# A change to a kernel

A Trainium2 kernel in raw Bass. Each change is traced through the code before it is run; then its result is given, and at the end why.

## The inputs

The reference program's inputs, by name, type and shape:

~~~text
L0_attn_x: float32 [4, 1024, 256]
L0_attn_w_q: float32 [256, 256]
L0_attn_w_k: float32 [256, 64]
L0_attn_w_v: float32 [256, 64]
L0_attn_w_o: float32 [256, 256]
L0_attn_attn_norm_w: float32 [256]
L0_attn_moe_norm_w: float32 [256]
L0_attn_gate_w: float32 [256, 8]
L0_attn_w1: float32 [8, 256, 128]
L0_attn_w3: float32 [8, 256, 128]
L0_attn_w2: float32 [8, 128, 256]
L0_ffn_gate_w: float32 [704, 256]
L0_ffn_up_w: float32 [704, 256]
L0_ffn_down_w: float32 [256, 704]
L0_ffn_gate_s: float32 [704]
L0_ffn_up_s: float32 [704]
L0_ffn_down_s: float32 [256]
~~~

## The kernel

This version passes the check below. Parts that the changes do not touch are left out, as marked.

~~~python
from contextlib import ExitStack
import numpy as np
import concourse.bass as bass
from concourse import mybir
P = 128
F32 = mybir.dt.float32
F32R = mybir.dt.float32r
BF16 = mybir.dt.bfloat16
ALU = mybir.AluOpType
ACT = mybir.ActivationFunctionType
AX_X = mybir.AxisListType.X
B, L, D = 4, 1024, 256
NH, NKV, HD = 16, 4, 16
NE, INTER = 8, 128
FI = 704
EPS = 1e-5
SCALE = HD ** -0.5
ROPE_BASE = 10000.0
TILES = L // P
CH = 512
CHUNKS = L // CH
CT = CH // P
KD = D // P
FM = -(-FI // P)
FIP = FM * P
GH = NH // NKV
QK = (NH + NKV) * HD
QKV = QK + NKV * HD
NEG = -1e30
# ... lines 30 to 33 left out
VW = 32
# ... lines 35 to 42 left out
def attention_plan():
# ... lines 44 to 46 left out
    for g in range(NKV):
        for c in range(CHUNKS):
            steps = (c + 1) * CT
            ahead = [("max", g + 1, c, u) for u in range(len(smax_units(c)))] if g + 1 < NKV else []
            for kt in range(steps):
# ... lines 52 to 65 left out
                lo, hi = len(ahead) * kt // steps, len(ahead) * (kt + 1) // steps
# ... lines 67 to 70 left out
NORM_JOBS = 4
# ... lines 72 to 86 left out
EARLY_FROM, EARLY = 6, 6
def early_steps(plan, j):
    lead = [s for s in plan if s[0] != "score"][:next(n for n, s in enumerate(plan) if s[0] == "score")]
    part = lead[EARLY * (j - EARLY_FROM):EARLY * (j - EARLY_FROM + 1)] if j >= EARLY_FROM else []
# ... lines 91 to 104 left out
class Count:
    def __init__(self, sem, per, base=0):
        self.sem, self.per, self.base = sem, per, base
    def at(self, b, k):
        return b * self.per + (k + self.base)
def build(nc, x, w_q, w_k, w_v, w_o, attn_w, moe_w, gate_w, w1, w3, w2,
# ... lines 111 to 128 left out
    with ctx:
        def sb(name, shape, dt):
            return ctx.enter_context(nc.sbuf_tensor(name, shape, dt))
        def sem(name):
            return ctx.enter_context(nc.semaphore(name))
        def count(name, per, base=0):
            return Count(sem(name), per, base)
        def pair(name, shape):
            return [sb(name + "_hi", shape, F32R), sb(name + "_lo", shape, F32R)]
        wqkv = pair("wqkv", [P, KD, QKV])
        wo = pair("wo", [P, KD, D])
        wg1 = pair("wg1", [P, KD, NE, INTER])
        wu3 = pair("wu3", [P, KD, NE, INTER])
        wd2 = pair("wd2", [P, NE, D])
        wgate = pair("wgate", [P, KD, P])
        fgate = pair("fgate", [P, KD, FIP])
        fup = pair("fup", [P, KD, FIP])
        fdown = pair("fdown", [P, FM, D])
        scale_g = sb("scale_g", [P, FM], F32)
        scale_u = sb("scale_u", [P, FM], F32)
        norm_a = sb("norm_a", [P, KD], F32)
        norm_m = sb("norm_m", [P, KD], F32)
        ident = sb("ident", [P, P], F32)
        identb = sb("identb", [P, P], BF16)
        causal = sb("causal", [P, P], BF16)
        pick = sb("pick", [P, NE, P], BF16)
        cos_t = sb("cos_t", [P, TILES, HD], F32)
        sin_t = sb("sin_t", [P, TILES, HD], F32)
        ramp = sb("ramp", [P, CT, NE], F32)
        half_neg = sb("half_neg", [P, 8], F32)
        xr = sb("xr", [P, 4, D], F32)
        st6 = sb("st6", [P, 4, 6], F32)
        mv = sb("mv", [P, TILES, 2], F32)
        rstd = sb("rstd", [P, TILES], F32)
        nmr = sb("nmr", [P, TILES], F32)
# ... lines 164 to 166 left out
        gsil = sb("gsil", [P, TILES, D], F32)
        vt = sb("vt", [P, TILES, NKV, VW], F32)
# ... lines 169 to 177 left out
        rt = sb("rt", [P, 8, CT, NE], F32)
        rs = sb("rs", [P, 10, CT], F32)
        cpart = sb("cpart", [P, CT, 3, NE], BF16)
        cT = sb("cT", [P, CHUNKS, CH], BF16)
        def shared(*stages):
            made, sizes = [], []
            for stage in stages:
                with ExitStack() as here:
                    got, size = [], 0
                    for name, shape, dt in stage:
                        got.append(here.enter_context(nc.sbuf_tensor(name, shape, dt)))
                        size += int(np.prod(shape[1:])) * (2 if dt == BF16 else 4)
                made.append(got)
                sizes.append(size)
            ctx.enter_context(nc.sbuf_tensor("hold_" + stages[0][0][0], [P, max(sizes)], mybir.dt.uint8))
            return made
        ((stage_w,), (qs, ks), (aoT_hi, aoT_lo, x1, hm, lgT, sgm, gu_hi, gu_lo)) = shared(
            [("stage_w", [P, 4, 2048], F32)],
            [("qs", [P, NH, L], BF16), ("ks", [P, NKV, L], BF16)],
            [("aoT_hi", [P, KD, CH], F32R), ("aoT_lo", [P, KD, CH], F32R), ("x1", [P, TILES, D], F32),
             ("hm", [P, CT, D], F32), ("lgT", [NE, CHUNKS, CH], F32), ("sgm", [P, 2, CH], F32),
             ("gu_hi", [P, 3, CH], F32R), ("gu_lo", [P, 3, CH], F32R)])
        ((pexp,), (xn, sgf, hd_hi, hd_lo)) = shared(
            [("pexp", [P, 4, 2, CH], F32)],
            [("xn", [P, CT, D], F32), ("sgf", [P, 2, CH], F32),
# ... lines 203 to 206 left out
        ((ao, ot), (qk, ra, rb, parts)) = shared(
            [("ao", [P, TILES, D], F32), ("ot", [P, 2, CH], F32)],
            [("qk", [P, 2, QK], F32), ("ra", [P, 2, QK], F32), ("rb", [P, 2, QK], F32),
             ("parts", [P, 2, 3, QK], BF16)])
        aoT, gu, hd, hmT = [aoT_hi, aoT_lo], [gu_hi, gu_lo], [hd_hi, hd_lo], [hmT_hi, hmT_lo]
        ps_spare = ctx.enter_context(nc.psum_tensor("ps_spare", [P, 2, 512], F32))
        ps_main = ctx.enter_context(nc.psum_tensor("ps_main", [P, 4, 512], F32))
# ... lines 214 to 226 stand in the diff
        ratt_done = count("ratt_done", CHUNKS, CHUNKS)
        xt_ps = count("xt_ps", NORM_JOBS, NORM_JOBS)
        xhi_done = count("xhi_done", NORM_JOBS, NORM_JOBS)
        xlo_done = count("xlo_done", NORM_JOBS, NORM_JOBS)
        qkv_ps = count("qkv_ps", TILES)
# ... lines 232 to 238 left out
        fg_ps = count("fg_ps", CHUNKS * FM)
        fu_ps = count("fu_ps", CHUNKS * FM)
        fsil_done = count("fsil_done", CHUNKS * FM)
        fh_done = count("fh_done", CHUNKS * FM)
        fhi_done = count("fhi_done", CHUNKS * FM)
        flo_done = count("flo_done", CHUNKS * FM)
        fd_ps = count("fd_ps", CHUNKS * FM)
# ... lines 246 to 276 left out
        N_EX = CHUNKS * NE
# ... lines 278 to 287 left out
        fin_done = count("fin_done", 2 * CHUNKS, 1)
        out_sem = count("out_sem", 16 * 2 * CHUNKS, 1)
# ... lines 290 to 293 left out
        x_v = x.rearrange("b (t p) d -> b p t d", p=P)
        out_v = out.rearrange("b (t p) d -> b p t d", p=P)
        staged = [
            ("wqkv", wqkv, KD * QKV, "norm_a"),
            ("fgate", fgate, KD * FIP, None),
            ("fup", fup, KD * FIP, None),
            ("fdown", fdown, FM * D, "down"),
            ("wo", wo, KD * D, None),
            ("wgate", wgate, KD * P, "norm_m"),
            ("wg1", wg1, KD * NE * INTER, "norm_m"),
            ("wu3", wu3, KD * NE * INTER, "norm_m"),
            ("wd2", wd2, NE * D, None),
        ]
        LOADS = {"wqkv": 3, "fgate": 1, "fup": 1, "fdown": 3, "wo": 1, "wgate": 1,
                 "wg1": KD, "wu3": KD, "wd2": 1}
        SLOT_OF = {name: n % 4 for n, (name, *_) in enumerate(staged)}
        ds_b = ao[:, 0, :]
        def landed(name):
            n = [s[0] for s in staged].index(name)
            return 16 * sum(LOADS[staged[m][0]] for m in range(n % 4, n + 1, 4))
        def flat(t):
            return t[:, :, :].rearrange("p a b -> p (a b)") if len(t.shape) == 3 else \
                t[:, :, :, :].rearrange("p a b c -> p (a b c)")
        def turned(half, src):
            views = []
            for k in range(KD):
# ... lines 320 to 330 stand in the diff
        def wait_apart(eng, sem, value):
            if not isinstance(value, int):
                value = eng.to_reg(value)
                eng.wait_ge(consts, 1)
            eng.wait_ge(sem, value)
# ... lines 336 to 363 stand in the diff
                    v = s.rearrange("p (k n) -> p k n", k=KD)
                    sp.dma_start(v[:, :, 0:NH * HD], w_q.rearrange("(k p) n -> p k n", p=P)).then_inc(i, 16)
# ... lines 366 to 377 stand in the diff
                    sp.dma_start(ds_b, fd_s.rearrange("(a n) -> a n", a=1).to_broadcast([P, D])).then_inc(i, 16)
# ... lines 379 to 385 stand in the diff
                    w = w1 if name == "wg1" else w3
                    v = s.rearrange("p (k e n) -> p k e n", k=KD, e=NE)
                    for k in range(KD):
                        sp.dma_start(v[:, k, :, :], w[:, k * P:(k + 1) * P, :].rearrange("e p n -> p e n")).then_inc(i, 16)
                else:
                    sp.dma_start(s.rearrange("p (e n) -> p e n", e=NE), w2.rearrange("e p n -> p e n")).then_inc(i, 16)
            def load_x(b, n, last):
                if n < 4:
                    wait_apart(sp, fin_done.sem, fin_done.at(b, 0))
                    wait_apart(sp, x_used.sem, x_used.at(b, 0))
                elif n < 2 * TILES + 4:
                    wait_apart(sp, x_used.sem, x_used.at(b, n - 3))
                else:
                    wait_apart(sp, fin_done.sem, fin_done.at(b, (n - 2 * TILES - 4) // 2 + 1))
                ahead = 1 if TILES <= n < 2 * TILES and not last else 0
                i = n % TILES
                sp.dma_start(xr[:, n % 4, :], x_v[b + ahead, :, i, :] if isinstance(b, int) else
                             x_v[bass.ds(b + ahead, 1), :, i, :].rearrange("a p d -> (a p) d"))\
                    .then_inc(x_in[n % 4].sem, 16)
            def body(b, last):
                for n in range(4):
                    load_x(b, n, last)
                sp.wait_ge(w_lo_done, len(staged))
                wait_apart(sp, fin_done.sem, fin_done.at(b, 0))
                wait_apart(sp, out_sem.sem, out_sem.at(b, 0))
                for c in range(CHUNKS):
                    wait_apart(sp, parts_out.sem, parts_out.at(b, (c + 1) * CT))
                    for a in range(2):
                        for t, (qp, kp) in enumerate(TERMS):
                            r, x = slice(t * HD, (t + 1) * HD), slice(c * CH, (c + 1) * CH)
                            row = kp % 2 * NKV * HD
                            if a == 0:
                                sp.dma_start(ks[r, :, x], qkT[row:row + NKV * HD, 6 + kp // 2, x])\
# ... lines 419 to 421 left out
                for s in plan:
                    if s[0] == "mrow":
                        _, g, c = s
# ... lines 425 to 429 left out
                for i in range(0, TILES, 2):
                    wait_apart(sp, fin_done.sem, fin_done.at(b, i // 2 + 1))
# ... lines 432 to 435 left out
                        out_v[bass.ds(b, 1), :, i:i + 2, :].rearrange("a p t d -> (a p) t d")
                    sp.dma_start(dst, x1[:, i:i + 2, :]).then_inc(out_sem.sem, 16)
            with sp.Fori(0, B - 1) as b:
                body(b, False)
            body(B - 1, True)
# ... lines 441 to 474 stand in the diff
                link(nc.gpsimd.tensor_scalar(ptmp[:, 0:CT], mv[:, t, 1], EPS, None, ALU.add))
                link(nc.gpsimd.tensor_tensor(rstd[:, t], ptmp[:, 0:CT], half_neg[:, 0:CT], ALU.pow))
                link(nc.gpsimd.tensor_tensor(nmr[:, t], mv[:, t, 0], rstd[:, t], ALU.mult))
                nc.gpsimd.tensor_scalar(nmr[:, t], nmr[:, t], -1.0, None, ALU.mult).then_inc(rstd_done.sem, 1)
                link(nc.gpsimd.tensor_tensor(ptmp[:, 4:8], rstd[:, t], rstd[:, t], ALU.mult))
                link(nc.gpsimd.tensor_tensor(ptmp[:, 4:8], ptmp[:, 4:8], mv[:, t, 1], ALU.mult))
                link(nc.gpsimd.tensor_scalar(ptmp[:, 4:8], ptmp[:, 4:8], EPS, None, ALU.add))
                nc.gpsimd.tensor_tensor(ratt[:, t], ptmp[:, 4:8], half_neg[:, 0:CT], ALU.pow)\
# ... lines 483 to 492 stand in the diff
                    k[0] += 1
                    ins.then_inc(pchain, 1)
                    wait_apart(pool, pchain, b * PCHAIN + k[0])
                def rope(i):
                    pool.wait_ge(qkv_out.sem, qkv_out.at(b, i + 1))
                    if i >= 2:
                        pool.wait_ge(parts_done.sem, parts_done.at(b, i - 1))
                    cos = cos_t[:, i, :].rearrange("p (a r h) -> p a r h", a=1, h=1)
                    for o, s in zip(blocks(ra[:, i % 2, :]), blocks(qk[:, i % 2, :])):
                        last = nc.gpsimd.tensor_tensor(o, s, cos.to_broadcast(list(o.shape)), ALU.mult)
                    last.then_inc(ra_done.sem, 1)
                def pool_side(steps):
                    for kind, *at in steps:
                        if kind == "hm":
                            c, = at
                            pool.wait_ge(st2_done.sem, st2_done.at(b, c + 1))
                            link(nc.gpsimd.tensor_tensor(ptmp2[:, c, :], mv2[:, c, :, 0], mv2[:, c, :, 0], ALU.mult))
# ... lines 510 to 513 left out
                        elif kind == "stats":
                            factors(b, at[0], link)
                def ones_below_k():
                    pool.wait_ge(w_lo_done, len(staged))
                    pool.wait_ge(fin_done.sem, fin_done.at(b, 0))
                    wait_apart(pool, out_sem.sem, out_sem.at(b, 0))
# ... lines 520 to 523 left out
                for j in range(CHUNKS * FM):
# ... lines 525 to 532 left out
                    nc.gpsimd.tensor_tensor(hd_lo[:, j % 2, :], sgf[:, j % 2, :], hd_hi[:, j % 2, :].bitcast(F32),
                                            ALU.subtract).then_inc(flo_done.sem, 1)
                d = 0
                for s in late:
                    pool_side([s])
                    if s[0] == "score" and s[3] >= s[2] * CT:
                        for pr in range(2):
# ... lines 540 to 542 left out
                            nc.gpsimd.affine_select(out=v, in_=v, compare_op=ALU.is_ge, fill=0.0, base=0,
                                                    pattern=[[0, 2], [1, P]], channel_multiplier=-1)\
                                .then_inc(tri_done.sem, 1)
                            d += 1
                for n in range(N_EX):
# ... lines 548 to 551 left out
                    nc.gpsimd.tensor_tensor(gu_lo[:, n % 3, :], sgm[:, n % 2, :], gu_hi[:, n % 3, :].bitcast(F32),
                                            ALU.subtract).then_inc(mlo_done.sem, 1)
# ... lines 554 to 556 left out
                body(b)
        @block.scalar
        def _(act):
            def take_norm(b, q, bank):
                c, k = divmod(q, KD)
# ... lines 562 to 582 stand in the diff
                    act.wait_ge(qkv_ps.sem, qkv_ps.at(b, i + 1))
                    if i >= 2:
                        act.wait_ge(ra_done.sem, ra_done.at(b, i - 1))
                        act.wait_ge(rb_done.sem, rb_done.at(b, i - 1))
                    if i == 0:
                        act.wait_ge(ratt_done.sem, ratt_done.at(b, 0))
                    nc.scalar.activation(qk[:, i % 2, :], ps_spare[:, 0, 0:QK], ACT.Copy, scale=ratt[:, i:i + 1])
                    nc.scalar.activation(vt[:, i, :, 0:HD],
                                         ps_spare[:, 0, QK:QKV].rearrange("p (h e) -> p h e", e=HD),
                                         ACT.Copy, scale=ratt[:, i:i + 1]).then_inc(qkv_out.sem, 1)
                def take_parts(i):
# ... lines 594 to 596 left out
                    nc.scalar.activation(qkT[:, 0:7, t], v[:, 0:7, :], ACT.Copy)
                    nc.scalar.activation(qkT[0:NKV * HD, 7, t], v[0:NKV * HD, 7, :], ACT.Copy)\
                        .then_inc(parts_out.sem, 1)
                def ffn_tail(c):
                    act.wait_ge(fd_ps.sem, fd_ps.at(b, (c + 1) * FM))
                    nc.scalar.activation(gsil[:, c * CT:(c + 1) * CT, :].rearrange("p t d -> p (t d)"),
# ... lines 603 to 606 left out
                for j in range(CHUNKS * FM):
                    c, m = divmod(j, FM)
# ... lines 609 to 615 left out
                    nc.scalar.activation(sgf[:, j % 2, :], ps_main[:, j % 2, :], ACT.Silu, scale=scale_g[:, m:m + 1])\
# ... lines 617 to 626 left out
                    nc.scalar.activation(hd_hi[:, j % 2, :], sgf[:, j % 2, :], ACT.Copy).then_inc(fhi_done.sem, 1)
                ffn_tail(CHUNKS - 1)
                def act_side(steps):
                    for kind, *at in steps:
# ... lines 631 to 637 left out
                        elif kind == "hmt":
                            c, k = at
                            act.wait_ge(hmt_ps.sem, hmt_ps.at(b, c * KD + k + 1))
                            nc.scalar.activation(hmT[0][:, k, c * CH:(c + 1) * CH], ps_spare[:, side_bank(c, k), :],
                                                 ACT.Copy).then_inc(hmhi_done.sem, 1)
                        elif kind == "lg":
                            c, = at
                            act.wait_ge(lg_ps.sem, lg_ps.at(b, c + 1))
                            nc.scalar.activation(lgT[:, c, :], ps_spare[0:NE, side_bank(c, 0), :], ACT.Copy)\
# ... lines 647 to 651 left out
                        elif kind == "ct_out":
                            c, = at
                            act.wait_ge(ct_ps.sem, ct_ps.at(b, c + 1))
                            nc.scalar.activation(cT[0:3 * NE, c, :],
                                                 ps_spare[0:3 * NE, side_bank(c, 0), :].bitcast(BF16)[:, 0:CH], ACT.Copy)\
                                .then_inc(ct_done.sem, 1)
                        elif kind == "xt":
                            take_norm(b, at[0], 1)
                for s in late:
                    act_side([s])
                    if s[0] == "score":
                        _, g, c, kt = s
                        q0 = max(0, kt - c * CT) * P
                        w = CH - q0
                        for pr in range(2):
# ... lines 667 to 670 left out
                            nc.scalar.activation(pexp[:, n % 4, :, 0:w], ps_main[:, 2 * pr:2 * pr + 2, 0:w], ACT.Exp,
                                                 scale=SCALE).then_inc(exp_done.sem, 1)
                    if s[0] == "value" and s[3] == (s[2] + 1) * CT - 1:
                        _, g, c, kt = s
# ... lines 675 to 678 left out
                        nc.scalar.activation(ot[:, h % 2, :], ps_acc[:, h % 2, :], ACT.Copy).then_inc(ot_done.sem, 1)
                for n in range(N_EX):
# ... lines 681 to 687 left out
                    if n >= 3:
                        act.wait_ge(md_ps.sem, md_ps.at(b, n - 2))
                    nc.scalar.activation(gu_hi[:, n % 3, :], sgm[:, n % 2, :], ACT.Copy).then_inc(mhi_done.sem, 1)
                    act_side(BESIDE_EXPERTS.get((n, "b"), []))
            with act.Fori(0, B) as b:
# ... lines 693 to 713 stand in the diff
                t = slice(c * CH, (c + 1) * CH)
                dve.wait_ge(xhi_done.sem, xhi_done.at(b, q + 1))
                nc.vector.tensor_tensor(xnT[1][:, k, t], ps_spare[:, bank, :], xnT[0][:, k, t].bitcast(F32),
                                        ALU.subtract).then_inc(xlo_done.sem, 1)
            linked = [0]
            def link(ins, wait):
# ... lines 720 to 757 stand in the diff
                    k[0] += 1
                    ins.then_inc(dchain, 1)
                    if wait:
                        wait(dve, dchain, b * DCHAIN + k[0])
                    else:
                        dve.wait_ge(dchain, b * DCHAIN + k[0])
                def got_x(n):
                    dve.wait_ge(x_in[n % 4].sem, x_in[n % 4].at(b, 16 * (n // 4 + 1)))
                def rope(i):
# ... lines 767 to 769 left out
                    for n, s in pair:
                        sn = sin_t[:, n, :].rearrange("p (a e two h) -> p a e two h", a=1, two=2, h=1)
                        dve.wait_ge(qkv_out.sem, qkv_out.at(b, n + 1))
                        for dst, src in zip(blocks(rb[:, s, :]), blocks(qk[:, s, :])):
                            dst, src = (v.rearrange("p a (e two) h -> p a e two h", two=2) for v in (dst, src))
                            for o in range(2):
                                d = dst[:, :, :, o, :]
                                last = nc.vector.tensor_tensor(d, src[:, :, :, 1 - o, :],
                                                               sn[:, :, :, o, :].to_broadcast(list(d.shape)), ALU.mult)
# ... lines 779 to 789 left out
                    for n, s in pair:
                        last = nc.vector.tensor_tensor(rb[:, s, :], ra[:, s, :], parts[:, s, 0, :], ALU.subtract)
# ... lines 792 to 795 left out
                    for n, s in pair:
                        nc.vector.tensor_tensor(parts[:, s, 2, :], rb[:, s, :], parts[:, s, 1, :], ALU.subtract)\
                            .then_inc(parts_done.sem, 1)
                def spare_step(s):
                    if s[0] == "max":
                        _, g, c, u = s
# ... lines 802 to 822 left out
                    elif s[0] == "mrow":
                        _, g, c = s
# ... lines 825 to 830 left out
                    elif s[0] == "turn":
                        _, g, c = s
                        dve.wait_ge(max_ps.sem, max_ps.at(b, spare[s] + 1))
                        src = ps_spare[:, bank_of(s), :].rearrange("p (t j e) -> p t j e", t=CT, j=GH)
# ... lines 835 to 843 left out
                for j in range(CHUNKS * FM):
# ... lines 845 to 851 left out
                    nc.vector.scalar_tensor_tensor(out=sgf[:, j % 2, :], in0=ps_main[:, 2 + j % 2, :],
                                                   scalar=scale_u[:, m:m + 1], in1=sgf[:, j % 2, :],
                                                   op0=ALU.mult, op1=ALU.mult).then_inc(fh_done.sem, 1)
# ... lines 855 to 858 left out
                def route(c, part):
# ... lines 860 to 869 left out
                    elif part == 1:
# ... lines 871 to 874 left out
                        nc.vector.tensor_tensor(rs[:, 4, :], rs[:, 2, :], rs[:, 0, :], ALU.subtract).then_inc(d_done.sem, 1)
# ... lines 876 to 880 left out
                    elif part == 3:
# ... lines 882 to 891 left out
                        link(nc.vector.tensor_tensor(rt[:, 0], rt[:, 7], cpart[:, :, 0, :], ALU.subtract))
                        link(nc.vector.tensor_copy(cpart[:, :, 1, :], rt[:, 0]))
                        nc.vector.tensor_tensor(cpart[:, :, 2, :], rt[:, 0], cpart[:, :, 1, :], ALU.subtract)\
                            .then_inc(cp_done.sem, 1)
                def add_moe(c):
                    dve.wait_ge(md_ps.sem, md_ps.at(b, (c + 1) * NE))
# ... lines 898 to 902 left out
                def finish(c, u):
# ... lines 904 to 907 left out
                    link(nc.vector.tensor_tensor(v, v, gsil[:, i:i + 2, :].rearrange("p t d -> p (t d)"), ALU.mult))
                    n = 2 * TILES + i
                    got_x(n)
                    got_x(n + 1)
                    nc.vector.tensor_tensor(v, v, xr[:, n % 4:n % 4 + 2, :].rearrange("p t d -> p (t d)"), ALU.add)\
                        .then_inc(fin_done.sem, 1)
                def dve_side(steps):
                    for kind, *at in steps:
                        if kind == "ao":
                            c, k = at
                            dve.wait_ge(aohi_done.sem, aohi_done.at(b, c * KD + k + 1))
                            nc.vector.tensor_tensor(aoT[1][:, k, :], ps_spare[:, side_bank(c, k), :],
                                                    aoT[0][:, k, :].bitcast(F32), ALU.subtract)\
# ... lines 921 to 923 left out
                        elif kind == "hm":
# ... lines 925 to 928 left out
                            for t in range(CT):
                                last = nc.vector.tensor_scalar(hm[:, t, :], x1[:, c * CT + t, :], r2[:, c, t:t + 1],
                                                               None, ALU.mult)
                            last.then_inc(hm_done.sem, 1)
                        elif kind == "hmt":
# ... lines 934 to 936 left out
                            nc.vector.tensor_tensor(hmT[1][:, k, t], ps_spare[:, side_bank(c, k), :],
                                                    hmT[0][:, k, t].bitcast(F32), ALU.subtract)\
                                .then_inc(hmlo_done.sem, 1)
                        elif kind == "route":
                            route(*at)
# ... lines 942 to 948 stand in the diff
                            norm_low(b, at[0], 1)
                        elif kind == "add":
                            add_moe(at[0])
                        elif kind == "finish":
                            finish(*at)
                def residual(c, u):
                    i = c * CT + 2 * u
                    for n in (i, i + 1):
                        got_x(n)
                        nc.vector.tensor_scalar(x1[:, n, :], xr[:, n % 4, :], rstd[:, n:n + 1], nmr[:, n:n + 1],
                                                ALU.mult, ALU.add).then_inc(x_used.sem, 1)
                    dve.wait_ge(x_used.sem, x_used.at(b, i + 2))
# ... lines 961 to 964 left out
                    nc.vector.bn_stats(st6[:, 2 * u, :], x1[:, i, :])
                    last = nc.vector.bn_stats(st6[:, 2 * u + 1, :], x1[:, i + 1, :])
                    if u:
                        link(last, wait_apart)
                        for t in range(CT):
                            last = nc.vector.bn_aggr(mv2[:, c, t, :], st6[:, t, :])
# ... lines 971 to 974 left out
                for n in range(N_EX):
# ... lines 976 to 979 left out
                    nc.vector.tensor_tensor(sgm[:, s, :], ps_main[:, 2 + s, :], sgm[:, s, :], ALU.mult)\
# ... lines 981 to 983 left out
                    nc.vector.tensor_tensor(sgm[:, s, :], ps_spare[:, 0, :], sgm[:, s, :], ALU.mult)\
# ... lines 985 to 993 left out
        def _(pe):
            def three(out_ap, a, bb, a_sel, b_sel, ks, first=True, last=True):
                todo = [(k, x, y) for k in ks for x, y in ((0, 0), (0, 1), (1, 0))]
                for n, (k, x, y) in enumerate(todo):
# ... lines 998 to 1000 left out
            def turn_norm(b, q, bank):
                c, k = divmod(q, KD)
                pe.wait_ge(x_used.sem, x_used.at(b, TILES + (c + 1) * CT))
                for t in range(CT):
# ... lines 1005 to 1015 stand in the diff
                    if i == 0:
                        pe.wait_ge(xlo_done.sem, xlo_done.at(b, 0))
                    else:
                        pe.wait_ge(qkv_out.sem, qkv_out.at(b, i))
                    three(ps_spare[:, 0, 0:QKV], xnT, wqkv, lambda t, k: t[:, k, i * P:(i + 1) * P],
                          lambda t, k: t[:, k, :], range(KD)).then_inc(qkv_ps.sem, 1)
                def turn_parts(i):
# ... lines 1023 to 1026 left out
                    for p in range(3):
                        for h in range(2):
                            nc.tensor.transpose(o[:, (2 * p + h) * P:(2 * p + h + 1) * P],
                                                parts[:, i % 2, p, h * P:(h + 1) * P], identb[:, :])
                        row = p % 2 * NKV * HD
                        last = nc.tensor.transpose(o[row:row + NKV * HD, (6 + p // 2) * P:(7 + p // 2) * P],
                                                   parts[:, i % 2, p, NH * HD:QK], identb[:, :])
# ... lines 1034 to 1041 left out
                def spare_step(s):
                    if s[0] == "max":
                        _, g, c, u = s
# ... lines 1045 to 1050 left out
                        for n, j in enumerate(heads):
# ... lines 1052 to 1056 left out
                            if diag:
                                ins = nc.tensor.matmul(o[:, kn - P:kn], identb[:, :], causal[:, :], start=False,
                                                       stop=True, skip_group_check=True)
                        ins.then_inc(max_ps.sem, 1)
                    elif s[0] == "mrow":
                        _, g, c = s
# ... lines 1063 to 1065 left out
                        for t in range(CT):
                            ins = nc.tensor.transpose(o[:, t * P:(t + 1) * P],
                                                      mpart[:, c, t, :, :].rearrange("p n j -> p (n j)"), identb[:, :])
                        ins.then_inc(max_ps.sem, 1)
                    elif s[0] == "turn":
                        _, g, c = s
# ... lines 1072 to 1078 left out
                def pe_side(steps):
                    for kind, *at in steps:
                        if kind == "ao":
                            c, k = at
                            if c == 0:
                                pe.wait_ge(max_used.sem, max_used.at(b, N_SPARE - 1))
                                if k == 0:
                                    pe.wait_ge(w_lo_done, len(staged))
# ... lines 1087 to 1144 left out
                def down(j, between):
# ... lines 1146 to 1161 left out
                for j in range(CHUNKS * FM):
# ... lines 1163 to 1167 left out
                    three(ps_main[:, j % 2, :], fgate, xnT, w_of, x_of, range(KD)).then_inc(fg_ps.sem, 1)
# ... lines 1169 to 1176 left out
                    three(ps_main[:, 2 + j % 2, :], fup, xnT, w_of, x_of, range(KD)).then_inc(fu_ps.sem, 1)
# ... lines 1178 to 1184 left out
                for s in [m for seg in segments(late) for m in micro_steps(seg)]:
                    if s[0] == "score":
                        _, g, c, kt, pr = s
# ... lines 1188 to 1196 left out
                        elif n == 0:
                            pe.wait_ge(fh_done.sem, fh_done.at(b, CHUNKS * FM))
# ... lines 1199 to 1204 left out
                    elif s[0] == "value":
                        _, g, c, kt, pr = s
# ... lines 1207 to 1228 left out
                def gate(n):
                    c, e = divmod(n, NE)
                    if n == 0:
                        pe.wait_ge(w_lo_done, len(staged))
# ... lines 1233 to 1287 left out
def rope_tables():
    half = HD // 2
# ... lines 1290 to 1293 left out
def kernel(**inputs):
# ... lines 1295 to 1300 left out
    for name in _INS:
# ... lines 1302 to 1304 left out
        args.append(nc.dram_tensor(f"in_{name}_dram", a.shape, _mybir.dt.from_np(a.dtype), kind="ExternalInput").ap())
    for name, a in zip(("cos", "sin"), rope_tables()):
        arrays[f"in_{name}_dram"] = a
        args.append(nc.dram_tensor(f"in_{name}_dram", a.shape, _mybir.dt.from_np(a.dtype), kind="ExternalInput").ap())
# ... lines 1309 to 1312 left out
~~~

## The check

Each version is built for the chip and then run in the instruction-level simulator with its race detector on. The run must end, and the outputs must be finite and agree with the reference within bounds. A version can fail by a data race, a semaphore race, a deadlock, NaN or inf, wrong values, a read of memory that it has not written, or a refusal by the build. The simulator fills memory that was never written with NaN and refuses most reads of bytes that still belong to an earlier tile.

## Change 1, to the kernel above

~~~diff
--- before.py
+++ after.py
@@ -214,13 +214,14 @@
         ps_acc = ctx.enter_context(nc.psum_tensor("ps_acc", [P, 2, 512], F32))
         w_in = [sem(f"w_in{i}") for i in range(4)]
         norm_in = sem("norm_in")
+        x_second = [sem(f"x_second{i}") for i in range(4)]
         small_in = sem("small_in")
         w_scaled = sem("w_scaled")
         w_hi_done = sem("w_hi_done")
         w_lo_done = sem("w_lo_done")
         consts = sem("consts")
         pchain0 = sem("pchain0")
-        x_in = [count(f"x_in{i}", 16 * 3 * TILES // 4, 16 * TILES // 4) for i in range(4)]
+        x_in = [count(f"x_in{i}", 16 * 3 * TILES // 4, 16) for i in range(4)]
         x_used = count("x_used", 2 * TILES, TILES)
         st_done = count("st_done", CHUNKS, CHUNKS)
         rstd_done = count("rstd_done", CHUNKS, CHUNKS)
@@ -320,11 +321,19 @@
                 i, o = src[:, k * QKV:(k + 1) * QKV], half[:, k, :]
                 for a in range(2):
                     c = slice(a * P, (a + 1) * P)
-                    views.append((o[:, c].rearrange("p (r h) -> p r h", r=HD), i[:, c].rearrange("p (h r) -> p r h", r=HD)))
+                    views.append((o[:, c].rearrange("p (r h) -> p r h", r=HD), i[:, c].rearrange("p (h r) -> p r h", r=HD), k))
                 c = slice(NH * HD, QK)
-                views.append((o[:, c].rearrange("p (r h) -> p r h", r=HD), i[:, c].rearrange("p (h r) -> p r h", r=HD)))
-                views.append((o[:, QK:QKV], i[:, QK:QKV]))
+                views.append((o[:, c].rearrange("p (r h) -> p r h", r=HD), i[:, c].rearrange("p (h r) -> p r h", r=HD), k))
+                views.append((o[:, QK:QKV], i[:, QK:QKV], k))
             return views
+        def split_views(name, half, src):
+            if name == "wqkv":
+                return [(o, i, norm_a[:, k:k + 1]) for o, i, k in turned(half, src)]
+            if name in ("wgate", "wg1", "wu3"):
+                n = src.shape[1] // KD
+                return [(flat(half)[:, k * n:(k + 1) * n], src[:, k * n:(k + 1) * n], norm_m[:, k:k + 1])
+                        for k in range(KD)]
+            return [(flat(half), src, None)]
         def blocks(t):
             return (t[:, 0:NH * HD].rearrange("p (a r h) -> p a r h", a=2, r=HD),
                     t[:, NH * HD:QK].rearrange("p (a r h) -> p a r h", a=1, r=HD))
@@ -336,28 +345,32 @@
         block = ctx.enter_context(nc.Block())
         @block.sync
         def _(sp):
+            for i in range(4):
+                sp.dma_start(xr[:, i, :], x_v[0, :, i, :]).then_inc(x_in[i].sem, 16)
             sp.dma_start(norm_a[:, :], attn_w.rearrange("(k p) -> p k", p=P),
                          allow_slow_non_contiguous=True).then_inc(norm_in, 16)
             sp.dma_start(norm_m[:, :], moe_w.rearrange("(k p) -> p k", p=P),
                          allow_slow_non_contiguous=True).then_inc(norm_in, 16)
-            sp.dma_start(cos_t[:, :, :], cos2.rearrange("(t p) n -> p t n", p=P)).then_inc(small_in, 16)
-            sp.dma_start(sin_t[:, :, :], sin2.rearrange("(t p) n -> p t n", p=P)).then_inc(small_in, 16)
+            def second_chunk():
+                for i in range(4):
+                    sp.dma_start(gsil[:, i, :], x_v[0, :, 4 + i, :]).then_inc(x_second[i], 16)
+            def small():
+                sp.dma_start(cos_t[:, :, :], cos2.rearrange("(t p) n -> p t n", p=P)).then_inc(small_in, 16)
+                sp.dma_start(sin_t[:, :, :], sin2.rearrange("(t p) n -> p t n", p=P)).then_inc(small_in, 16)
+                for t, s in ((scale_g, fg_s), (scale_u, fu_s)):
+                    sp.dma_start(t[:, 0:FM - 1], s[0:(FM - 1) * P].rearrange("(m p) -> p m", p=P),
+                                 allow_slow_non_contiguous=True).then_inc(small_in, 16)
+                    n = FI - (FM - 1) * P
+                    sp.dma_start(t[0:n, FM - 1:FM], s[(FM - 1) * P:FI].rearrange("(m p) -> p m", m=1),
+                                 allow_slow_non_contiguous=True).then_inc(small_in, 16)
             sp.wait_ge(consts, 1)
-            for t, s in ((scale_g, fg_s), (scale_u, fu_s)):
-                sp.dma_start(t[:, 0:FM - 1], s[0:(FM - 1) * P].rearrange("(m p) -> p m", p=P),
-                         allow_slow_non_contiguous=True).then_inc(small_in, 16)
-                n = FI - (FM - 1) * P
-                sp.dma_start(t[0:n, FM - 1:FM], s[(FM - 1) * P:FI].rearrange("(m p) -> p m", m=1),
-                         allow_slow_non_contiguous=True).then_inc(small_in, 16)
-            for i in range(4):
-                sp.dma_start(xr[:, i, :], x_v[0, :, i, :]).then_inc(x_in[i].sem, 16)
             for n, (name, _, cols, _) in enumerate(staged):
                 s = stage_w[:, n % 4, 0:cols]
                 i = w_in[n % 4]
-                if n == 4:
-                    for t in range(4, TILES):
-                        sp.wait_ge(x_used.sem, t - 3)
-                        sp.dma_start(xr[:, t - 4, :], x_v[0, :, t, :]).then_inc(x_in[t - 4].sem, 16)
+                if n == 1:
+                    second_chunk()
+                elif n == 4:
+                    small()
                 if n >= 4:
                     sp.wait_ge(w_lo_done, n - 3)
                 if name == "wqkv":
@@ -366,12 +379,10 @@
                     sp.dma_start(v[:, :, NH * HD:QK], w_k.rearrange("(k p) n -> p k n", p=P)).then_inc(i, 16)
                     sp.dma_start(v[:, :, QK:QKV], w_v.rearrange("(k p) n -> p k n", p=P)).then_inc(i, 16)
                 elif name in ("fgate", "fup"):
-                    sp.wait_ge(consts, 1 + SLOT_OF[name])
                     v = s.rearrange("p (k n) -> p k n", k=KD)
                     w = fg_w if name == "fgate" else fu_w
                     sp.dma_start(v[:, :, 0:FI], w.rearrange("(k p) n -> p k n", p=P)).then_inc(i, 16)
                 elif name == "fdown":
-                    sp.wait_ge(consts, 4)
                     v = s.rearrange("p (m n) -> p m n", m=FM)
                     sp.dma_start(v[:, 0:FM - 1, :], fd_w[0:(FM - 1) * P, :].rearrange("(m p) n -> p m n", p=P)).then_inc(i, 16)
                     sp.dma_start(v[0:FI - (FM - 1) * P, FM - 1, :], fd_w[(FM - 1) * P:FI, :]).then_inc(i, 16)
@@ -379,7 +390,7 @@
                 elif name == "wo":
                     sp.dma_start(s.rearrange("p (k n) -> p k n", k=KD), w_o.rearrange("(k p) n -> p k n", p=P)).then_inc(i, 16)
                 elif name == "wgate":
-                    sp.wait_ge(consts, 6)
+                    sp.wait_ge(consts, 4)
                     sp.dma_start(s.rearrange("p (k n) -> p k n", k=KD)[:, :, 0:NE],
                                  gate_w.rearrange("(k p) n -> p k n", p=P)).then_inc(i, 16)
                 elif name in ("wg1", "wu3"):
@@ -441,34 +452,22 @@
             sp.wait_ge(out_sem.sem, out_sem.at(B, 0))
         @block.gpsimd
         def _(pool):
-            v = stage_w
+            def stage(name, k):
+                return stage_w[:, SLOT_OF[name], 0:k * (FIP if k == KD else D)].rearrange("p (k n) -> p k n", k=k)
+            for name in ("fgate", "fup"):
+                nc.gpsimd.memset(stage(name, KD)[:, :, FI:FIP], 0.0)
+            nc.gpsimd.memset(stage("fdown", FM)[:, FM - 1, :], 0.0)
             nc.gpsimd.memset(scale_g[:, :], 0.0)
             nc.gpsimd.memset(scale_u[:, :], 0.0).then_inc(consts, 1)
-            nc.gpsimd.memset(v[:, 1, 0:KD * FIP], 0.0).then_inc(consts, 1)
-            nc.gpsimd.memset(v[:, 2, 0:KD * FIP], 0.0).then_inc(consts, 1)
-            nc.gpsimd.memset(v[:, 3, 0:FM * D], 0.0).then_inc(consts, 1)
             n = [0]
             def link(ins):
                 n[0] += 1
                 ins.then_inc(pchain0, 1)
                 pool.wait_ge(pchain0, n[0])
-            nc.gpsimd.memset(ident[:, :], 0.0).then_inc(fin_done.sem, 1)
-            nc.gpsimd.memset(identb[:, :], 0.0).then_inc(out_sem.sem, 1)
-            nc.gpsimd.memset(causal[:, :], 0.0)
             nc.gpsimd.memset(half_neg[:, :], -0.5).then_inc(moe_added.sem, 1)
-            nc.gpsimd.memset(vt[:, :, :, :], 1.0)
-            nc.gpsimd.memset(cT[:, :, :], 0.0)
-            link(nc.gpsimd.memset(pick[:, :, :], 0.0))
-            for m in (ident, identb):
-                nc.gpsimd.affine_select(out=m[:, :], in_=m[:, :], compare_op=ALU.not_equal, fill=1.0, base=0,
-                                        pattern=[[-1, P]], channel_multiplier=1)
-            nc.gpsimd.affine_select(out=causal[:, :], in_=causal[:, :], compare_op=ALU.is_ge, fill=NEG, base=0,
-                                    pattern=[[-1, P]], channel_multiplier=1)
-            for part in range(3):
-                link(nc.gpsimd.affine_select(out=pick[:, :, :], in_=pick[:, :, :], compare_op=ALU.not_equal, fill=1.0,
-                                             base=-part * NE, pattern=[[-1, NE], [0, P]], channel_multiplier=1))
-            nc.gpsimd.iota(ramp[:, :, :], pattern=[[0, CT], [-1, NE]], base=NE, channel_multiplier=0,
-                           allow_small_or_imprecise_dtypes=True).then_inc(consts, 1)
+            link(nc.gpsimd.memset(ident[:, :], 0.0))
+            nc.gpsimd.affine_select(out=ident[:, :], in_=ident[:, :], compare_op=ALU.not_equal, fill=1.0, base=0,
+                                    pattern=[[-1, P]], channel_multiplier=1).then_inc(consts, 1)
             def factors(b, c, link):
                 t = slice(c * CT, (c + 1) * CT)
                 wait_apart(pool, st_done.sem, st_done.at(b, c + 1))
@@ -483,10 +482,28 @@
                     .then_inc(ratt_done.sem, 1)
             for c in range(CHUNKS):
                 factors(-1, c, link)
+            nc.gpsimd.memset(identb[:, :], 0.0).then_inc(out_sem.sem, 1)
+            nc.gpsimd.memset(causal[:, :], 0.0).then_inc(fin_done.sem, 1)
+            nc.gpsimd.memset(vt[:, :, :, :], 1.0)
+            nc.gpsimd.memset(cT[:, :, :], 0.0)
+            link(nc.gpsimd.memset(pick[:, :, :], 0.0))
+            nc.gpsimd.affine_select(out=identb[:, :], in_=identb[:, :], compare_op=ALU.not_equal, fill=1.0, base=0,
+                                    pattern=[[-1, P]], channel_multiplier=1)
+            nc.gpsimd.affine_select(out=causal[:, :], in_=causal[:, :], compare_op=ALU.is_ge, fill=NEG, base=0,
+                                    pattern=[[-1, P]], channel_multiplier=1)
+            for part in range(3):
+                link(nc.gpsimd.affine_select(out=pick[:, :, :], in_=pick[:, :, :], compare_op=ALU.not_equal, fill=1.0,
+                                             base=-part * NE, pattern=[[-1, NE], [0, P]], channel_multiplier=1))
+            nc.gpsimd.iota(ramp[:, :, :], pattern=[[0, CT], [-1, NE]], base=NE, channel_multiplier=0,
+                           allow_small_or_imprecise_dtypes=True).then_inc(consts, 1)
             pool.wait_ge(w_lo_done, SLOT_OF["wgate"] + 1)
-            nc.gpsimd.memset(v[:, SLOT_OF["wgate"], 0:KD * P], 0.0).then_inc(consts, 1)
+            nc.gpsimd.memset(stage_w[:, SLOT_OF["wgate"], 0:KD * P], 0.0).then_inc(consts, 1)
+            pool.wait_ge(w_hi_done, len(staged))
+            cols = NE * D
+            nc.gpsimd.tensor_tensor(flat(wd2[1]), stage_w[:, SLOT_OF["wd2"], 0:cols], flat(wd2[0]).bitcast(F32),
+                                    ALU.subtract).then_inc(w_lo_done, 1)
+            pool.wait_ge(w_lo_done, len(staged))
             pool.wait_ge(small_in, 16 * 6)
-            pool.wait_ge(consts, 6)
             def body(b):
                 k = [0]
                 def link(ins):
@@ -562,21 +579,24 @@
                 act.wait_ge(xt_ps.sem, xt_ps.at(b, q + 1))
                 nc.scalar.activation(xnT[0][:, k, c * CH:(c + 1) * CH], ps_spare[:, bank, :], ACT.Copy)\
                     .then_inc(xhi_done.sem, 1)
-            for q in range(NORM_JOBS):
-                take_norm(-1, q, q % 2)
-            act.wait_ge(norm_in, 16 * 2)
-            for n, (name, halves, cols, scale) in enumerate(staged):
-                if scale:
-                    act.wait_ge(w_scaled, sum(1 for s in staged[:n + 1] if s[3]))
+            def high(n):
+                name, halves, cols, _ = staged[n]
+                if name == "fdown":
+                    act.wait_ge(w_scaled, 1)
                 else:
                     act.wait_ge(w_in[n % 4], landed(name))
-                src = stage_w[:, n % 4, 0:cols]
-                if name == "wqkv":
-                    for o, i in turned(halves[0], src):
-                        last = nc.scalar.activation(o, i, ACT.Copy)
-                else:
-                    last = nc.scalar.activation(flat(halves[0]), src, ACT.Copy)
+                for o, i, factor in split_views(name, halves[0], stage_w[:, n % 4, 0:cols]):
+                    last = nc.scalar.activation(o, i, ACT.Copy, scale=1.0 if factor is None else factor)
                 last.then_inc(w_hi_done, 1)
+            act.wait_ge(norm_in, 16 * 2)
+            high(0)
+            take_norm(-1, 0, 0)
+            take_norm(-1, 1, 1)
+            high(1)
+            take_norm(-1, 2, 0)
+            take_norm(-1, 3, 1)
+            for n in range(2, len(staged)):
+                high(n)
             act.wait_ge(small_in, 16 * 6)
             def body(b):
                 def take_qkv(i):
@@ -693,21 +713,21 @@
                 body(b)
         @block.vector
         def _(dve):
-            def stats(c, got, link):
+            def stats(c, src, got, link):
                 for t in range(CT):
                     got(c * CT + t)
-                    last = nc.vector.bn_stats(st6[:, t, :], xr[:, t, :])
+                    last = nc.vector.bn_stats(st6[:, t, :], src[:, t, :])
                 link(last, wait_apart)
                 for t in range(CT):
                     last = nc.vector.bn_aggr(mv[:, c * CT + t, :], st6[:, t, :])
                 last.then_inc(st_done.sem, 1)
-            def normalise(b, c):
+            def normalise(b, c, src=xr):
                 dve.wait_ge(rstd_done.sem, rstd_done.at(b, c + 1))
                 if c:
                     dve.wait_ge(xt_ps.sem, xt_ps.at(b, KD))
                 for t in range(CT):
                     i = c * CT + t
-                    nc.vector.tensor_scalar(xn[:, t, :], xr[:, t, :], rstd[:, i:i + 1], nmr[:, i:i + 1],
+                    nc.vector.tensor_scalar(xn[:, t, :], src[:, t, :], rstd[:, i:i + 1], nmr[:, i:i + 1],
                                             ALU.mult, ALU.add).then_inc(x_used.sem, 1)
             def norm_low(b, q, bank):
                 c, k = divmod(q, KD)
@@ -720,38 +740,41 @@
                 linked[0] += 1
                 ins.then_inc(dchain0, 1)
                 wait(dve, dchain0, linked[0])
-            for c in range(CHUNKS):
-                stats(c, lambda t: dve.wait_ge(x_in[t % 4].sem, 16 * (t // 4 + 1)), link)
-                normalise(-1, c)
-                norm_low(-1, KD * c, 0)
-                norm_low(-1, KD * c + 1, 1)
-            dve.wait_ge(norm_in, 16 * 2)
-            scaled = 0
-            for n, (name, halves, cols, scale) in enumerate(staged):
-                s = stage_w[:, n % 4, 0:cols]
-                dve.wait_ge(w_in[n % 4], landed(name))
-                if scale == "down":
-                    v = s.rearrange("p (m n) -> p m n", m=FM)
+            def low(n):
+                name, halves, cols, _ = staged[n]
+                src = stage_w[:, n % 4, 0:cols]
+                if name == "fdown":
+                    v = src.rearrange("p (m n) -> p m n", m=FM)
+                    dve.wait_ge(w_in[n % 4], landed(name))
                     nc.vector.tensor_tensor(v, v, ao[:, 0:1, :].to_broadcast([P, FM, D]), ALU.mult)\
                         .then_inc(w_scaled, 1)
-                    scaled += 1
-                elif scale:
-                    half = cols // KD
-                    t = norm_a if scale == "norm_a" else norm_m
-                    for k in range(KD):
-                        v = s[:, k * half:(k + 1) * half]
-                        last = nc.vector.tensor_scalar(v, v, t[:, k:k + 1], None, ALU.mult)
-                    last.then_inc(w_scaled, 1)
-                    scaled += 1
                 dve.wait_ge(w_hi_done, n + 1)
-                if name == "wqkv":
-                    for (o, i), (hi, _) in zip(turned(halves[1], s), turned(halves[0], s)):
+                for (o, i, factor), (hi, _, _) in zip(split_views(name, halves[1], src), split_views(name, halves[0], src)):
+                    if factor is None:
                         last = nc.vector.tensor_tensor(o, i, hi.bitcast(F32), ALU.subtract)
-                else:
-                    last = nc.vector.tensor_tensor(flat(halves[1]), s, flat(halves[0]).bitcast(F32), ALU.subtract)
+                    else:
+                        last = nc.vector.scalar_tensor_tensor(out=o, in0=i, scalar=factor, in1=hi.bitcast(F32),
+                                                              op0=ALU.mult, op1=ALU.subtract)
                 last.then_inc(w_lo_done, 1)
+            def first_x(t):
+                dve.wait_ge(x_in[t].sem if t < 4 else x_second[t - 4], 16)
+            stats(0, xr, first_x, link)
+            dve.wait_ge(st_done.sem, 1)
+            stats(1, gsil, first_x, link)
+            dve.wait_ge(norm_in, 16 * 2)
+            low(0)
+            normalise(-1, 0)
+            norm_low(-1, 0, 0)
+            norm_low(-1, 1, 1)
+            normalise(-1, 1, gsil)
+            low(1)
+            norm_low(-1, 2, 0)
+            norm_low(-1, 3, 1)
+            for n in range(2, len(staged) - 1):
+                low(n)
+            dve.wait_ge(w_lo_done, len(staged))
             dve.wait_ge(small_in, 16 * 6)
-            dve.wait_ge(consts, 6)
+            dve.wait_ge(consts, 4)
             def body(b):
                 k = [0]
                 def link(ins, wait=None):
@@ -942,7 +965,7 @@
                         elif kind == "last":
                             spare_step(last_turn)
                         elif kind == "stats":
-                            stats(at[0], lambda t: got_x(TILES + t), link)
+                            stats(at[0], xr, lambda t: got_x(TILES + t), link)
                         elif kind == "norm":
                             normalise(b, at[0])
                         elif kind == "xt":
@@ -1005,11 +1028,12 @@
                     last = nc.tensor.transpose(ps_spare[:, bank, t * P:(t + 1) * P], xn[:, t, k * P:(k + 1) * P],
                                                ident[:, :])
                 last.then_inc(xt_ps.sem, 1)
-            pe.wait_ge(consts, 5)
+            pe.wait_ge(consts, 2)
             for q in range(NORM_JOBS):
                 if q >= 2:
                     pe.wait_ge(xlo_done.sem, q - 1)
                 turn_norm(-1, q, q % 2)
+            pe.wait_ge(consts, 3)
             pe.wait_ge(w_lo_done, 4)
             def body(b):
                 def project(i):
~~~

### Trace

1. The hunks, in order.
- Semaphores: adds `x_second` (4); the `x_in` base goes 32 → 16.
- `turned` returns triples; `split_views` is new.
- Sync prologue: the xr loads move first, chunk 1 goes to `gsil[:, 0:4]`, `small()` is issued at n = 4, and the `consts` waits change.
- GpSimd: pad memsets of stage slots 1, 2, 3; ident is made early and the other constants later; the low half of `wd2` is computed here.
- Scalar: `high(n)` folds the norm weight in through `scale`, interleaved with `take_norm`.
- Vector: `stats` and `normalise` take a source; `low(n)` uses `scalar_tensor_tensor`; new order, ending in `w_lo_done` 9 and `consts` 4.
- Body: the `stats` call passes `xr`.
- Tensor: waits `consts` 2, then 3.

2. Does the new `x_in` base count right? The prologue now puts one DMA on each slot, so each semaphore stands at 16. Each batch has 24 loads, 6 per slot, which is 96 = `16 * 3 * TILES // 4`. `got_x(0)` at b = 0 waits for 16 + 16 = 32, the first body load; n = 23 waits for 16*6 + 16 = 112, the sixth. For b = 3, n = 0 the wait is 288 + 32 = 320. All agree. The prologue's wait for 16 cannot be met by a body load, because `load_x(0, n<4)` waits for `x_used.at(0, 0)` = 8, which comes after all eight normalise instructions. That wait also protects xr.

3. Who writes gsil before `stats(1, gsil, ...)`? `second_chunk()` loads tiles 4..7 into rows 0..3, and `first_x(4..7)` waits for `x_second[0..3]` at 16. `normalise(-1, 1, gsil)` reads rows t = 0..3. The next writer shown is `ffn_tail`, behind `fd_ps`, whose matmuls follow the prologue transposes of the normalised xn. gsil is a plain `sb` tensor and overlays nothing. Closed.

4. `consts`: GpSimd raises it to 1 (scale_u memset), 2 (ident), 3 (iota), 4 (wgate memset). The fgate view is `0:1536` as k = 2, n = 768, cleared at 704:768. The fdown view is 6 x 256 with row 5 cleared, after which the DMA fills 64 partitions of it. These memsets come before scale_u on the same engine. The Trainium skill's GPSIMD page says each core works on its own 16 partitions, starts N+1 after its share of N, and all eight must finish for completion, so `consts` 1 covers the earlier memsets. The sync queue waits for 1 before any stage load and before `small()`. The pads are therefore written before any reader.

5. Does wgate's `sp.wait_ge(consts, 4)` close a cycle? Its memset waits for `w_lo_done` 2, after `low(1)`. `low(1)` needs `w_hi_done` 2, hence only loads 0 and 1, which are already issued. GpSimd first passes `factors`, needing st_done 1 and 2, which need only x loads. There is no cycle. `w_lo_done` 2 also means both readers of slot 1 are done.

6. Prologue trips. Vector: stats 0, stats 1, low 0, normalise 0, norm_low 0 and 1, normalise 1, low 1, norm_low 2 and 3. Scalar: high 0, take 0 and 1, high 1, take 2 and 3. Tensor: q = 0 waits for x_used -16 + 12 + 8 = 4; q = 2 waits for 8 and `xlo_done` 1; q = 3 waits for `xlo_done` 2. `normalise(-1, 1)` waits for `xt_ps` 2, so chunk 0 of xn has been read. `take_norm(-1, 0)` waits for xt_ps 1, which needs normalise 0, which needs low 0 and `w_hi_done` 1, already given by high 0. `low(1)` needs high 1, which follows take 1, whose transposes need only chunk 0. norm_low 2 needs take 2, which needs bank 0 released by norm_low 0. Every wait has its increment earlier in the chain. PSUM bank 0 is rewritten at q = 2 only after xlo 1, bank 1 at q = 3 after xlo 2.

7. Is st6 rewritten too early by stats 1? `dve.wait_ge(st_done.sem, 1)` follows the last bn_aggr of chunk 0. The bn_aggr reads follow the link on `dchain0`.

8. Weight splitting. In `wqkv`, each k gives four views with `norm_a[:, k:k+1]`; Scalar writes round(i * factor), and Vector computes i * factor - hi over matching views. For wg1, n = 2048 // 2 = 1024, and flat's column k*1024 matches the k-major layout; wgate gives n = 128. Both engines wait for `norm_in` 32. A [P, 1] scale is legal on Scalar and a [P, 1] scalar on Vector, and all are in SBUF at partition 0. fdown: Vector waits `w_in[3]` 48, multiplies in place and raises `w_scaled` to 1; Scalar waits for that, and Vector's subtraction waits for `w_hi_done` 4. Vector no longer waits on `w_in` elsewhere, but `w_hi_done` n+1 follows Scalar's wait on it.

9. Slot reuse: load n waits for `w_lo_done` n - 3, giving 1, 2, 3, 4, 5 for n = 4..8. Load 8 goes to slot 0 after `low(4)`. Slot 0's wait values are 48, 64, 80; each next load comes after the Scalar wait on the previous value.

10. Can GpSimd's increment of `w_lo_done` satisfy an intermediate wait? It is issued after `w_hi_done` 9, so after load 8, so after the sync queue saw 5 from Vector's low 0..4. It may precede low 5, 6 or 7, making 6 come from GpSimd. The waits below 9 are 1..5 (sync), 2 (GpSimd) and 4 (Tensor), all met by Vector's increments alone. The waits for 9 need all nine increments, whichever is last, as `small_in` 96 needs all six DMAs. No wait for 6, 7 or 8 is printed. Closed by that order and by counting, though GpSimd's increment is unordered with those of low 5, 6 and 7.

11. GpSimd's wd2 operands: slot 0, 2048 columns, equal to `flat(wd2[1])`; all in SBUF, none in PSUM. DMA landing and `wd2[0]` are both covered by `w_hi_done` 9. The overlays of stage_w are qs/ks and aoT, x1 and others. The ks DMA waits for `w_lo_done` 9, `ones_below_k` waits for it too, Vector waits for it before its body, and Tensor waits at the first "ao". The late low half cannot be overwritten first by these.

12. Moved constants. identb, causal, vt, cT and pick finish before the iota gives 3, and Tensor waits for 3 before `body`. Scalar's write of vt waits for `qkv_ps`, behind that. The identb affine_select follows `link(... pick ...)`. `fin_done` 1 and `out_sem` 1 still come from GpSimd, ahead of `consts` 4, which Vector awaits before any fin_done increment; the sync queue waits fin_done at `load_x`. half_neg precedes the linked ident memset, so `factors` reads written data.

13. ds_b in `ao` shares bytes with qk. Scalar writes qk after `qkv_ps`, and Tensor waits `w_lo_done` 4, after fdown's low half. `x_used` base 8 matches the eight normalise increments. `small()` makes six DMAs: cos, sin and two each for two scales. Its local names n, s, t do not disturb the caller's loop.

14. Weighing: no fault found. The riskiest access is GpSimd's subtraction for `wd2` with its unordered increment on `w_lo_done`; the line `pool.wait_ge(w_hi_done, len(staged))` places it after the fifth Vector increment, and full-count waits cover the rest. The forecast is a pass, with remaining doubt about how the detector sees two unordered incrementing engines.

Verdict before the run: it passes the check (chance of passing: 77 in 100).

### Result

The version passed the check.

## Why change 1 passed

A near version failed with a semaphore race:

~~~text
SemaphoreRace: SP (I-62) increments semaphore 111:x_in0 from 16 to 32 and is not ordered after DVE (I-2259)'s wait for it >= 16, which can be met by SP (I-52) (incremented it to 16) and also by this update: on hardware the wait may pass after either.
~~~

From that version to this one:

~~~diff
--- before.py
+++ after.py
@@ -215,4 +215,5 @@
         w_in = [sem(f"w_in{i}") for i in range(4)]
         norm_in = sem("norm_in")
+        x_second = [sem(f"x_second{i}") for i in range(4)]
         small_in = sem("small_in")
         w_scaled = sem("w_scaled")
@@ -221,5 +222,5 @@
         consts = sem("consts")
         pchain0 = sem("pchain0")
-        x_in = [count(f"x_in{i}", 16 * 3 * TILES // 4, 16 * TILES // 4) for i in range(4)]
+        x_in = [count(f"x_in{i}", 16 * 3 * TILES // 4, 16) for i in range(4)]
         x_used = count("x_used", 2 * TILES, TILES)
         st_done = count("st_done", CHUNKS, CHUNKS)
@@ -353,5 +354,5 @@
             def second_chunk():
                 for i in range(4):
-                    sp.dma_start(gsil[:, i, :], x_v[0, :, 4 + i, :]).then_inc(x_in[i].sem, 16)
+                    sp.dma_start(gsil[:, i, :], x_v[0, :, 4 + i, :]).then_inc(x_second[i], 16)
             def small():
                 sp.dma_start(cos_t[:, :, :], cos2.rearrange("(t p) n -> p t n", p=P)).then_inc(small_in, 16)
@@ -757,5 +758,5 @@
                 last.then_inc(w_lo_done, 1)
             def first_x(t):
-                dve.wait_ge(x_in[t % 4].sem, 16 * (t // 4 + 1))
+                dve.wait_ge(x_in[t].sem if t < 4 else x_second[t - 4], 16)
             stats(0, xr, first_x, link)
             dve.wait_ge(st_done.sem, 1)
~~~

The easiest place to break was the early load of the second four x tiles. The original prologue reused each `x_in` semaphore only after `sp.wait_ge(x_used.sem, t - 3)`, so Vector had passed its wait for 16 before the second DMA was issued. The change drops that wait and issues `second_chunk()` at n = 1.

In the near version those DMAs also incremented `x_in[i]`. The message names the result: SP (I-62) takes `x_in0` from 16 to 32 and is not ordered after DVE (I-2259)'s wait for 16, which I-52 is meant to meet.

The passing version has `.then_inc(x_second[i], 16)`, and `first_x` waits on `x_second[t - 4]`. Each `x_in` gets one prologue DMA, so the base becomes 16. The next increment comes from `load_x`, behind `x_used.at(0, 0)` = 8, after both chunks are normalised.

The deciding rule is in the message. The Trainium skill's DMA page supports it: a DMA raises its semaphore piecewise to 16, so two in flight on one semaphore can fill a count before the first has landed. The near version on a chip: not run.

The trace in hindsight. Steps 2 and 3 decided it: one prologue DMA per `x_in`, body loads held behind `x_used` 8, and gsil rows awaited on `x_second`. Recounted: base 16, 96 per batch, waits of 32, 112 and 320. The trace did not say why separate semaphores were needed, and ranked the `wd2` increment on `w_lo_done` as riskiest; the pass settles its doubt for the checker, on this build only. Steps 3, 10 and 11 lean on printed lines alone, with other writers of gsil, waits and overlaid uses possibly in left-out lines.

To carry over. When a prefetch is moved ahead of the wait that used to separate two DMAs, check whether both raise one semaphore while a wait for the first count is still open and the second increment is not ordered after the first, and recount the base that later waits use.
